# A change to a kernel

A Trainium2 kernel in raw Bass. Each change is traced through the code before it is run; then its result is given, and at the end why.

## The inputs

The reference program's inputs, by name, type and shape:

~~~text
x: float32 [8, 112, 256]
ctx_1024: float32 [8, 375, 256]
mask_SxS2_ik0: int32 [112, 375]
L0_attn_w_qkv: float32 [256, 768]
L0_attn_b_qkv: float32 [768]
L0_attn_w_out: float32 [256, 256]
L0_attn_b_out: float32 [256]
L0_xattn_Wq: float32 [256, 256]
L0_xattn_Wk: float32 [256, 256]
L0_xattn_Wv: float32 [256, 256]
L0_ffn_W1: float32 [1024, 256]
L0_ffn_b1: float32 [1024]
L0_ffn_W2: float32 [256, 1024]
L0_ffn_b2: float32 [256]
~~~

## The kernel

This version passes the check below. Parts that the changes do not touch are left out, as marked.

~~~python
from contextlib import ExitStack
import concourse.bass as bass
from concourse import mybir
ALU = mybir.AluOpType
ACT = mybir.ActivationFunctionType
AX = mybir.AxisListType
F32 = mybir.dt.float32
F32R = mybir.dt.float32r
BF16 = mybir.dt.bfloat16
I32 = mybir.dt.int32
B, S, D = 8, 112, 256
T = B * S
P = 128
KD = D // P
NH, DH = 16, 16
S2 = 375
CC, CP = 3, 125
F = 1024
FB = F // P
TC = 512
HALVES = 2
HB = B // HALVES
HT = HB * S
NG, GH = 4, 4
QUAD = 32
WARM, WARM_GAP = 30, 6
EDGE = S - 1 - 64
MAGIC = 0x5F3759DF
STRIDE, WINDOW = 32, 64
EPS = 1e-5
BIG = -1.0e30
PARTS = 3
QK = 6 * DH
QKM = QK + 2
Q_RUNS = [(0, 0, 3), (3, 0, 2), (5, 0, 1)]
K_RUNS = [(0, 0, 3), (3, 1, 2), (5, 2, 1)]
def build(nc, x, ctx_rows, ctx_cols, mask, w_qkv, b_qk, b_v, w_out, b_out, wq, wk, wv_t,
          w1_t, b1, w2_t, b2, eye, eye_b, k_ones, band, band_t, out):
    with ExitStack() as stack:
        def sb(name, shape, dt=F32, where=stack):
            return where.enter_context(nc.sbuf_tensor(name, shape, dt))
        def bank(name):
            return stack.enter_context(nc.psum_tensor(name, [P, 512], F32))
        def sem(name):
            return stack.enter_context(nc.semaphore(name))
# ... lines 46 to 56 left out
        bout_s = sb("bout_s", [S, D])
        b1_s = sb("b1_s", [P, FB])
        b2_s = sb("b2_s", [S, D])
        eye_s = sb("eye_s", [P, P])
# ... lines 61 to 93 left out
        w1_s = sb("w1_s", [P, KD, F])
        w2_s = sb("w2_s", [P, FB, D])
        w1_r = sb("w1_r", [P, KD, F], F32R)
        w2_r = sb("w2_r", [P, FB, D], F32R)
        wsum = sb("wsum", [P, 2, 4])
        thr = sb("thr", [P, 3, 2])
        low_s = sb("low_s", [P, 2, TC])
        with ExitStack() as first:
            wqkv_s = sb("wqkv_s", [P, KD, 3 * D], F32, first)
            wh_s = sb("wh_s", [P, KD, 3 * D], F32R, first)
            part_s = sb("part_s", [P, 4, PARTS, HT], BF16, first)
            rest_s = sb("rest_s", [P, 2, HT], F32, first)
        ctx_r = sb("ctx_r", [CP, B * CC, D])
        sc_s = sb("sc_s", [S, S2])
# ... lines 108 to 116 left out
            ctx_t = sb("ctx_t", [P, KD, B * S2], F32, early)
        xh_t = sb("xh_t", [P, KD, T], F32R)
        xl_t = sb("xl_t", [P, KD, T], F32R)
        h_s = sb("h_s", [P, 4, HT])
        hh_s = sb("hh_s", [P, FB, T], F32R)
        hl_s = sb("hl_s", [P, FB, T], F32R)
        parts_d = nc.dram_tensor("parts_d", (2, PARTS, P, 2, T), BF16, kind="Internal").ap()
        banks = [bank(f"bank{i}") for i in range(8)]
        def sems(names):
            return [sem(n) for n in names.split()]
        ld_eye, ld_x0, ld_x1, ld_qk, ld_v, ld_c, ld_wx = sems("ld_eye ld_x0 ld_x1 ld_qk ld_v ld_c ld_wx")
        ld_x = [ld_x0, ld_x1]
        ld_ctxt, ld_ctxr = sems("ld_ctxt0 ld_ctxt1 ld_ctxt2 ld_ctxt3"), sems("ld_ctxr0 ld_ctxr1 ld_ctxr2 ld_ctxr3")
        ld_w = sems("ld_w1 ld_w2")
        warm_ok, ones_ok, vones_ok, kones_ok, mask_ok, ovz_ok = sems("warm_ok ones_ok vones_ok kones_ok mask_ok ovz_ok")
        st_ok, mv_ok, var_ok, root_ok, xn_ok = sems("st_ok mv_ok var_ok root_ok xn_ok")
        wh_ok, wl_ok, xnl_ok = sems("wh_ok wl_ok xnl_ok")
        xnp_ok, xnt_ok, qkp_ok, p1_ok, r1_ok, p2_ok, p3_ok, vp_ok, v_ok, xb_ok = sems(
            "xnp_ok xnt_ok qkp_ok p1_ok r1_ok p2_ok p3_ok vp_ok v_ok xb_ok")
        pw_ok = sems("pw_ok0 pw_ok1 pw_ok2 pw_ok3")
        qk_ld = sems("qk_ld0 qk_ld1")
        wa_p, wa_ok, ws_ok, wsp_ok, thr_sum, thr_mean, thr_ok, low_ok, tern_ok = sems(
            "wa_p wa_ok ws_ok wsp_ok thr_sum thr_mean thr_ok low_ok tern_ok")
        s_ok, max_ok, mt_ok, sh_ok, sl_ok, shift_ld = sems("s_ok max_ok mt_ok sh_ok sl_ok shift_ld")
        woh_ok, wol_ok, otl_ok, ytl_ok = sems("woh_ok wol_ok otl_ok ytl_ok")
        st_p, exp_ok, pv_ok, ov_ok, op_ok, rec_ok, o_ok, otp_ok, ot_ok, ao_ok, x1_ok = sems(
            "st_p exp_ok pv_ok ov_ok op_ok rec_ok o_ok otp_ok ot_ok ao_ok x1_ok")
        xr_ok, xtp_ok, xt_ok, ttp_ok, tt_ok, s2_ok, sc_ok, nm2_ok, e2_ok, r2_ok = sems(
            "xr_ok xtp_ok xt_ok ttp_ok tt_ok s2_ok sc_ok nm2_ok e2_ok r2_ok")
        ptp_ok, pt_ok, yp_ok, yt_ok, co_ok, x2_ok = sems(
            "ptp_ok pt_ok yp_ok yt_ok co_ok x2_ok")
        x3p_ok, x3h_ok, x3l_ok, hp_ok, h_ok, hh_ok, hho_ok, hl_ok, f_ok, y2_ok, xb2_ok, st_out = sems(
            "x3p_ok x3h_ok x3l_ok hp_ok h_ok hh_ok hho_ok hl_ok f_ok y2_ok xb2_ok st_out")
        warm_s = x1_s[:, 0, :].bitcast(BF16)[:, 0:HT]
        def by_vector(h, f):
            return h == 1 and f % 2 == 1
        def after(eng, signal, count):
            if count > 0:
                eng.wait_ge(signal, count)
        V0, OV, OP, SMALL, AO = 4, 4, 5, 6, 7
        XT, TT, SC, YY, PT, CO = 0, 0, 1, 2, 3, 5
        HID = (6, 7)
        OUT = (4, 0, 1, 3)
        block = stack.enter_context(nc.Block())
        @block.sync
        def _(sp):
            for h in range(HALVES):
                sp.dma_start(x_s[:, HB * h:HB * h + HB, :],
                             x[HB * h:HB * h + HB].rearrange("b s d -> s b d")).then_inc(ld_x[h], 16)
                if h == 0:
                    sp.dma_start(wqkv_s[:, :, 0:2 * D],
                                 w_qkv[:, 0:2 * D].rearrange("(k p) e -> p k e", p=P)).then_inc(ld_qk, 16)
                    sp.dma_start(bqk_s[:], b_qk).then_inc(ld_qk, 16)
            sp.dma_start(wqkv_s[:, :, 2 * D:3 * D],
                         w_qkv[:, 2 * D:3 * D].rearrange("(k p) e -> p k e", p=P)).then_inc(ld_v, 16)
            sp.dma_start(bv_s[:], b_v.partition_broadcast(S)).then_inc(ld_v, 16)
            for dst, src in ((eyeb_s, eye_b), (band_s, band), (bandt_s, band_t), (mask_i, mask),
                             (bout_s, b_out.partition_broadcast(S)), (b2_s, b2.partition_broadcast(S)), (b1_s, b1)):
                sp.dma_start(dst[:], src).then_inc(ld_c, 16)
            sp.dma_start(k_st[QK:QKM].rearrange("p h t -> p (h t)"), k_ones).then_inc(kones_ok, 16)
            for w, src in ((wq_s, wq), (wk_s, wk), (wvt_s, wv_t), (wout_s, w_out)):
                sp.dma_start(w[:], src.rearrange("(k p) e -> p k e", p=P)).then_inc(ld_wx, 16)
            def stack_parts(h, side, i):
                for m in (2 * side, 2 * side + 1):
                    sp.wait_ge(pw_ok[m], 16 * (h + 1))
                dst, runs = ((q_st, Q_RUNS), (k_st, K_RUNS))[side]
                row, part, count = runs[i]
                toks = slice(HT * h, HT * h + HT)
                if side == 0:
                    src = parts_d[0, part:part + count, :, :, toks].rearrange("c (d g) k t -> (c d) (g k) t", d=DH)
                else:
                    src = parts_d[1, part, :, :, toks].rearrange(
                        "(d g) k t -> d (g k) t", d=DH).unsqueeze(0).to_broadcast([count, DH, NH, HT])
                sp.dma_start(dst[DH * row:DH * (row + count), :, toks], src).then_inc(qk_ld[h], 16)
            def parts_to_dram(n):
                h, m = n // 4, n % 4
                sp.wait_ge(p3_ok, n + 1)
                sp.dma_start(parts_d[m // 2, :, :, m % 2, HT * h:HT * h + HT].rearrange("c p t -> p c t"),
                             part_s[:, m]).then_inc(pw_ok[m], 16)
            for n in range(4):
# ... lines 197 to 202 left out
            for b in range(B):
                sp.wait_ge(sl_ok, b + 1)
                for r in range(2):
                    sp.dma_start(q_st[QK + r:QK + r + 1, :, S * b:S * b + S],
                                 shift[:, r, :]).then_inc(shift_ld, 16)
                for side, i in (((0, 0),), ((0, 1), (0, 2), (1, 0)), ((1, 1), (1, 2)))[b] if b < 3 else ():
                    stack_parts(1, side, i)
            for b in range(B):
                sp.wait_ge(y2_ok, b + 1)
                sp.dma_start(out[b], x_s[:, b, :]).then_inc(st_out, 16)
            sp.wait_ge(st_out, 16 * B)
        @block.gpsimd
        def _(pool):
            def ternary(i):
                pool.wait_ge(thr_ok, 2)
                w, t = ((w1_s, w1_r), (w2_s, w2_r))[i]
                wf = w[:].rearrange("p a b -> p (a b)")
                tf = t[:].rearrange("p a b -> p (a b)")
                for c in range(KD * F // TC):
                    n = KD * F // TC * i + c
                    sl = slice(TC * c, TC * c + TC)
                    after(pool, tern_ok, n - 1)
                    pool.tensor_scalar(low_s[:, c % 2, :], wf[:, sl], thr[:, 2, i:i + 1], None, ALU.is_lt).then_inc(low_ok, 1)
                    pool.tensor_scalar(wf[:, sl], wf[:, sl], thr[:, 1, i:i + 1], None, ALU.is_gt).then_inc(low_ok, 1)
                    pool.wait_ge(low_ok, 2 * n + 2)
                    pool.tensor_tensor(tf[:, sl], wf[:, sl], low_s[:, c % 2, :], ALU.subtract).then_inc(tern_ok, 1)
            pool.memset(warm_s, 0.0).then_inc(warm_ok, 1)
            pool.dma_start(eye_s[:], eye).then_inc(ld_eye, 16)
            for c in range(5):
                cols = slice(P * c, P * c + P) if c < 4 else slice(2 * D, 3 * D)
                pool.wait_ge(wh_ok, c + 1)
                pool.tensor_tensor(wl_s[:, :, cols], wqkv_s[:, :, cols], wh_s[:, :, cols].bitcast(F32),
                                   ALU.subtract).then_inc(wl_ok, 1)
            for n in range(8):
                pool.wait_ge(p2_ok, n + 1)
                pool.tensor_tensor(part_s[:, n % 4, 2, :], rest_s[:, n % 2, :], part_s[:, n % 4, 1, :],
                                   ALU.subtract).then_inc(p3_ok, 1)
                if n == 0:
                    pool.memset(ones_s[:], 1.0).then_inc(ones_ok, 1)
                    pool.memset(v_s[:, :, :, DH:DH + 1], 1.0).then_inc(vones_ok, 1)
            pool.wait_ge(woh_ok, 1)
            pool.tensor_tensor(wout_l[:], wout_s[:], wout_h[:].bitcast(F32), ALU.subtract).then_inc(wol_ok, 1)
            pool.wait_ge(ld_c, 16 * 7)
            pool.wait_ge(xn_ok, B)
# ... lines 247 to 249 left out
            pool.wait_ge(xnp_ok, 2 * KD)
            pool.tensor_tensor(wvt_l[:], wvt_s[:], wvt_h[:].bitcast(F32), ALU.subtract).then_inc(wol_ok, 1)
            def ctx_cols_load(c):
                cols = slice(2 * S2 * c, 2 * S2 * (c + 1))
                pool.dma_start(ctx_t[:, :, cols], ctx_cols[:, cols].rearrange("(k p) t -> p k t", p=P)).then_inc(ld_ctxt[c], 16)
            def ctx_rows_load(c):
                rows = slice(2 * CC * c, 2 * CC * (c + 1))
                pool.dma_start(ctx_r[:, rows, :],
                               ctx_rows.rearrange("(c p) d -> p c d", p=CP)[:, rows, :]).then_inc(ld_ctxr[c], 16)
            pool.wait_ge(shift_ld, 32 * 3)
            for k in range(KD):
                pool.dma_start(w1_s[:, k, :], w1_t[P * k:P * k + P, :]).then_inc(ld_w[0], 16)
            pool.wait_ge(shift_ld, 32 * 4)
            for k in range(KD):
                pool.dma_start(w2_s[:, FB // 2 * k:FB // 2 * (k + 1), :],
                               w2_t.rearrange("(k p) d -> p k d", p=P)[:, FB // 2 * k:FB // 2 * (k + 1), :]).then_inc(ld_w[1], 16)
            pool.wait_ge(qk_ld[1], 16 * (len(Q_RUNS) + len(K_RUNS)))
            pool.wait_ge(qkp_ok, 8)
            pool.wait_ge(vp_ok, B)
            ctx_cols_load(0)
            for c in range(HB):
                pool.wait_ge(shift_ld, 32 * (c + 5))
                if c + 1 < HB:
                    ctx_cols_load(c + 1)
                ctx_rows_load(c)
            pool.wait_ge(thr_sum, 1)
            pool.tensor_scalar(thr[:, 0, :], thr[:, 0, :], 1.0 / (F * D), 1e-8, ALU.mult, ALU.max).then_inc(thr_mean, 1)
            pool.wait_ge(thr_mean, 1)
            for j, c in ((1, 0.5), (2, -0.5)):
                pool.tensor_scalar(thr[:, j, :], thr[:, 0, :], c, None, ALU.mult).then_inc(thr_ok, 1)
            ternary(0)
            ternary(1)
            for b in range(B):
                pool.wait_ge(x2_ok, b + 1)
                pool.tensor_tensor(x_s[:, b, :], x1_s[:, b, :], b2_s[:], ALU.add).then_inc(xb2_ok, 1)
        @block.scalar
        def _(act):
            def wide(n, at=0):
                return banks[n][:, at:at + KD * S].rearrange("p (k s) -> p k s", k=KD)
            def rows_out(h):
                for k in range(KD):
                    act.wait_ge(xnp_ok, KD * h + k + 1)
                    act.copy(xnh_t[:, k, HT * h:HT * h + HT], banks[k][:, 0:HT]).then_inc(xnt_ok, 1)
            def first_part(n):
                act.wait_ge(qkp_ok, n + 1)
                after(act, pw_ok[n % 4], 16 * (n // 4))
                act.activation(part_s[:, n % 4, 0, :], banks[2 + n % 2][:, 0:HT], ACT.Identity,
                               bias=bqk_s[:, n % 4:n % 4 + 1]).then_inc(p1_ok, 1)
            def second_part(n):
                act.wait_ge(r1_ok, n + 1)
                act.copy(part_s[:, n % 4, 1, :], rest_s[:, n % 2, :]).then_inc(p2_ok, 1)
            for c in range(5):
                cols = slice(P * c, P * c + P) if c < 4 else slice(2 * D, 3 * D)
                act.wait_ge(*((ld_qk, 32) if c < 4 else (ld_v, 32)))
                act.copy(wh_s[:, :, cols], wqkv_s[:, :, cols]).then_inc(wh_ok, 1)
            rows_out(0)
            first_part(0)
            for n in range(1, 4):
                first_part(n)
                second_part(n - 1)
            second_part(3)
            rows_out(1)
            first_part(4)
            for n in range(5, 8):
                first_part(n)
# ... lines 315 to 320 left out
            def shift_high(b):
                act.wait_ge(mt_ok, b + 1)
                after(act, shift_ld, 32 * b)
                act.copy(shift[:, 0, :], banks[SMALL][0:NH, 0:S]).then_inc(sh_ok, 1)
            def values_out(b):
                act.wait_ge(pv_ok, NG * b + NG)
                after(act, op_ok, b)
                act.copy(ov_s[:], banks[OV][:, 0:NG * S].rearrange("p (g s) -> p g s", g=NG)).then_inc(ov_ok, 1)
            def probs(b, g):
                n = NG * b + g
                act.wait_ge(st_p, n + 1)
                after(act, pv_ok, n - 1)
                act.activation(pt_s[:, g % 2, :, :],
                               banks[2 + g % 2][0:S, 0:GH * S].rearrange("p (h s) -> p h s", h=GH),
                               ACT.Exp, scale=DH ** -0.5).then_inc(exp_ok, 1)
            def heads_out(b):
                act.wait_ge(otp_ok, b + 1)
                after(act, ao_ok, b)
                act.copy(ot_h[:], wide(SMALL)).then_inc(ot_ok, 1)
            def a_slot(b):
                if 0 <= b - 1 < B:
                    shift_high(b - 1)
                if 0 <= b - 3 < B:
                    values_out(b - 3)
                if 0 <= b - 2 < B:
                    probs(b - 2, 0)
                    probs(b - 2, 1)
                if 0 <= b - 3 < B:
                    heads_out(b - 3)
                if b == 3:
                    act.wait_ge(wol_ok, 1)
                    act.copy(wvt_h[:], wvt_s[:]).then_inc(woh_ok, 1)
                if 0 <= b - 2 < B:
                    probs(b - 2, 2)
                    probs(b - 2, 3)
            def norm_out(b):
                act.wait_ge(xtp_ok, b + 1)
                after(act, ttp_ok, b)
                act.copy(xt_s[:], wide(XT)).then_inc(xt_ok, 1)
            def query_out(b):
                act.wait_ge(ttp_ok, b + 1)
                after(act, s2_ok, b)
                act.copy(tt_s[:], wide(TT, KD * S)).then_inc(tt_ok, 1)
            def cross_probs(b):
                act.wait_ge(nm2_ok, b + 1)
                after(act, ptp_ok, b)
                after(act, r2_ok, b)
                act.activation(p2_s[:], sc_s[:], ACT.Exp, bias=red_s[:, 0:1],
                               accum_out=red_s[:, 1:2]).then_inc(e2_ok, 1)
            def probs_out(b):
                act.wait_ge(ptp_ok, b + 1)
                after(act, yp_ok, b)
                act.copy(p2t_s[:], banks[PT][0:CP, 0:CC * S].rearrange("p (c s) -> p c s", c=CC)).then_inc(pt_ok, 1)
            def context_out(b):
                act.wait_ge(yp_ok, b + 1)
                after(act, co_ok, b)
                act.copy(yt_h[:], wide(YY)).then_inc(yt_ok, 1)
            def x_slot(b):
                if 0 <= b - 1 < B:
                    probs_out(b - 1)
                if b + 1 < B:
                    norm_out(b + 1)
                if b < B:
                    cross_probs(b)
                if 0 <= b - 1 < B:
                    context_out(b - 1)
                if b + 1 < B:
                    query_out(b + 1)
            def ffn_in(h):
                for k in range(KD):
                    act.wait_ge(x3p_ok, KD * h + k + 1)
                    act.copy(xh_t[:, k, HT * h:HT * h + HT], banks[HID[k]][:, 0:HT]).then_inc(x3h_ok, 1)
            def ffn_hidden(h, f):
                n = FB * h + f
                act.wait_ge(hp_ok, n + 1)
                after(act, hl_ok, n - 3)
                act.activation(h_s[:, n % 4, :], banks[HID[n % 2]][:, 0:HT], ACT.Gelu,
                               bias=b1_s[:, f:f + 1]).then_inc(h_ok, 1)
                if f:
                    hidden_high(h, f - 1)
                if f == FB - 1:
                    hidden_high(h, f)
            def hidden_high(h, f):
                if not by_vector(h, f):
                    n = FB * h + f
                    act.wait_ge(h_ok, n + 1)
                    act.copy(hh_s[:, f, HT * h:HT * h + HT], h_s[:, n % 4, :]).then_inc(hh_ok, 1)
            for b in range(B):
                a_slot(b)
            shift_high(B - 1)
            values_out(B - 3)
            probs(B - 2, 0)
            probs(B - 2, 1)
            norm_out(0)
            heads_out(B - 3)
            probs(B - 2, 2)
            probs(B - 2, 3)
            query_out(0)
            values_out(B - 2)
            probs(B - 1, 0)
            probs(B - 1, 1)
            norm_out(1)
            cross_probs(0)
            heads_out(B - 2)
            probs(B - 1, 2)
            query_out(1)
            probs(B - 1, 3)
            values_out(B - 1)
            probs_out(0)
            norm_out(2)
            cross_probs(1)
            heads_out(B - 1)
            context_out(0)
            query_out(2)
            for b in range(2, B - 1):
                x_slot(b)
            act.wait_ge(ld_c, 16 * 7)
            probs_out(B - 2)
            ffn_in(0)
            cross_probs(B - 1)
            context_out(B - 2)
            act.wait_ge(s2_ok, B)
            ffn_hidden(0, 0)
            probs_out(B - 1)
            ffn_hidden(0, 1)
            ffn_hidden(0, 2)
            context_out(B - 1)
            for f in range(3, FB):
                ffn_hidden(0, f)
            ffn_in(1)
            for f in range(FB):
                ffn_hidden(1, f)
        @block.vector
        def _(dve):
            def row_stats(n, b):
                dve.bn_stats(stats[:, n, b, :], (x_s if n == 0 else x1_s)[:, b, :]).then_inc(st_ok, 1)
            def root_guess(n, h):
                cols = slice(HB * h, HB * h + HB)
                call = HALVES * n + h
                dve.wait_ge(st_ok, HB * (call + 1))
                for b in range(HB * h, HB * h + HB):
                    dve.bn_aggr(mv[:, n, b, :], stats[:, n, b, :]).then_inc(mv_ok, 1)
                dve.wait_ge(mv_ok, HB * (call + 1))
                v = var[:, n, cols]
                dve.tensor_scalar(v, mv[:, n, cols, 1], EPS, None, ALU.add).then_inc(var_ok, 1)
                dve.wait_ge(var_ok, call + 1)
                dve.tensor_scalar(root[:, n, 0, cols].bitcast(I32), v.bitcast(I32), -0.5, float(MAGIC),
                                  ALU.mult, ALU.add).then_inc(root_ok, 1)
            def newton_step(n, h, i):
                cols = slice(HB * h, HB * h + HB)
                v, y, done = var[:, n, cols], root[:, n, i, cols], 10 * (HALVES * n + h) + 3 * i
                dve.wait_ge(root_ok, done + 1)
                dve.tensor_tensor(tmp[:, 0, cols], y, y, ALU.mult).then_inc(root_ok, 1)
                dve.wait_ge(root_ok, done + 2)
                dve.scalar_tensor_tensor(tmp[:, 1, cols], tmp[:, 0, cols], -0.5, v,
                                         ALU.mult, ALU.mult).then_inc(root_ok, 1)
                dve.wait_ge(root_ok, done + 3)
                dve.scalar_tensor_tensor(root[:, n, i + 1, cols], tmp[:, 1, cols], 1.5, y,
                                         ALU.add, ALU.mult).then_inc(root_ok, 1)
            def inverse_root(n, h):
                root_guess(n, h)
                for i in range(3):
                    newton_step(n, h, i)
                dve.wait_ge(root_ok, 10 * (HALVES * n + h + 1))
            def normalize(dst, n, b, signal):
                dve.tensor_scalar(dst, (x_s if n == 0 else x1_s)[:, b, :], mv[:, n, b, 0:1], root[:, n, 3, b:b + 1],
                                  ALU.subtract, ALU.mult).then_inc(signal, 1)
            def remainder(n):
                dve.wait_ge(p1_ok, n + 1)
                after(dve, p3_ok, n - 1)
                dve.scalar_tensor_tensor(rest_s[:, n % 2, :], banks[2 + n % 2][:, 0:HT], bqk_s[:, n % 4:n % 4 + 1],
                                         part_s[:, n % 4, 0, :], ALU.add, ALU.subtract).then_inc(r1_ok, 1)
            def rows_low(h):
                for k in range(KD):
                    dve.wait_ge(xnt_ok, KD * h + k + 1)
                    dve.tensor_tensor(xnl_t[:, k, HT * h:HT * h + HT], banks[k][:, 0:HT],
                                      xnh_t[:, k, HT * h:HT * h + HT].bitcast(F32), ALU.subtract).then_inc(xnl_ok, 1)
            def add_value_bias(b):
                dve.wait_ge(ld_v, 32)
                dve.wait_ge(vp_ok, b + 1)
                dve.tensor_tensor(v_s[:, b, :, 0:DH],
                                  banks[V0 + b % 4][0:S, 0:D].rearrange("p (h d) -> p h d", h=NH),
                                  bv_s[:].rearrange("p (h d) -> p h d", h=NH), ALU.add).then_inc(v_ok, 1)
            dve.wait_ge(ld_x[0], 16)
            for b in range(HB):
                row_stats(0, b)
            inverse_root(0, 0)
            for b in range(HB):
                normalize(xn_s[:, b, :], 0, b, xn_ok)
            dve.wait_ge(ld_x[1], 16)
            for b in range(HB, B):
                row_stats(0, b)
            rows_low(0)
            root_guess(0, 1)
            newton_step(0, 1, 0)
            remainder(0)
            newton_step(0, 1, 1)
            remainder(1)
            newton_step(0, 1, 2)
            dve.wait_ge(root_ok, 10 * HALVES)
            normalize(xn_s[:, 4, :], 0, 4, xn_ok)
# ... lines 522 to 531 left out
            for n in range(4, 8):
                remainder(n)
            for b in range(HB, B):
                add_value_bias(b)
            def weight_sum(i, k):
                dve.wait_ge(ld_w[i], 32)
                n = KD * F // 4
                w = (w1_s, w2_s)[i]
                dve.tensor_reduce(wsum[:, i, k:k + 1], w[:].rearrange("p a b -> p (a b)")[:, n * k:n * k + n],
                                  AX.X, ALU.add, apply_absolute_value=True).then_inc(ws_ok, 1)
            def weight_totals():
                dve.wait_ge(wsp_ok, 1)
                dve.tensor_reduce(thr[:, 0, :], banks[AO][:, 0:8].rearrange("p (i k) -> p i k", k=4),
                                  AX.X, ALU.add).then_inc(thr_sum, 1)
            def low_part(low, high, bank_n, done, n, signal):
                dve.wait_ge(done, n + 1)
                dve.tensor_tensor(low[:], banks[bank_n][:, 0:KD * S].rearrange("p (k s) -> p k s", k=KD),
                                  high[:].bitcast(F32), ALU.subtract).then_inc(signal, 1)
            def clear_values_bank():
                dve.wait_ge(v_ok, B)
                dve.memset(banks[OV][:, 0:NG * S], 0.0).then_inc(ovz_ok, 1)
            def cross_mask():
                dve.wait_ge(ld_c, 16 * 7)
                dve.tensor_scalar(mask_s, mask_i[:], 0.0, BIG, ALU.is_equal, ALU.mult).then_inc(mask_ok, 1)
            def shift_low(b):
                dve.wait_ge(sh_ok, b + 1)
                dve.tensor_tensor(shift[:, 1, :], banks[SMALL][0:NH, 0:S], shift[:, 0, :], ALU.subtract).then_inc(sl_ok, 1)
            def row_max(b, g):
                dve.wait_ge(s_ok, NG * b + g + 1)
                if g == 0:
                    after(dve, mt_ok, b)
                dve.tensor_reduce(nmax[:, GH * g:GH * g + GH],
                                  banks[g % 2][0:S, 0:GH * S].rearrange("p (h s) -> p h s", h=GH),
                                  AX.X, ALU.max, negate=True).then_inc(max_ok, 1)
            def divide(b):
                dve.wait_ge(op_ok, b + 1)
                after(dve, otp_ok, b)
                o = banks[OP][0:S, :].rearrange("p (h d) -> p h d", d=QUAD)
                dve.reciprocal(rec_s[:], o[:, :, DH]).then_inc(rec_ok, 1)
                dve.wait_ge(rec_ok, b + 1)
                dve.tensor_tensor(o_s[:].rearrange("p (h d) -> p h d", h=NH), o[:, :, 0:DH],
                                  rec_s[:].unsqueeze(2).to_broadcast([S, NH, DH]), ALU.mult).then_inc(o_ok, 1)
            def heads_low(b):
                after(dve, ao_ok, b)
                low_part(ot_l, ot_h, SMALL, ot_ok, b, otl_ok)
            def context_low(b):
                after(dve, co_ok, b)
                low_part(yt_l, yt_h, YY, yt_ok, b, ytl_ok)
            def residual(b):
                dve.wait_ge(ao_ok, b + 1)
                dve.wait_ge(xb_ok, b + 1)
                dve.tensor_tensor(x1_s[:, b, :], banks[AO][0:S, 0:D], x_s[:, b, :], ALU.add).then_inc(x1_ok, 1)
                dve.wait_ge(x1_ok, b + 1)
                row_stats(1, b)
            def a_slot(b):
                if 0 <= b - 1 < B:
                    shift_low(b - 1)
                if b == B - 1:
                    weight_sum(1, 3)
                if b < B:
                    row_max(b, 0)
                if 0 <= b - 3 < B:
                    divide(b - 3)
                if b < B:
                    for g in range(1, NG):
                        row_max(b, g)
                        if b == 1 and g == 1:
                            clear_values_bank()
                        if 0 <= 3 * (b - 4) + g - 3 < 8 - (b == B - 1):
                            weight_sum((3 * (b - 4) + g - 3) // 4, (3 * (b - 4) + g - 3) % 4)
                        if 0 <= b - 3 and g == 2:
                            heads_low(b - 3)
                        if b == B - 1:
                            if g == 1:
                                root_guess(1, 0)
                            newton_step(1, 0, g - 1)
                if 0 <= b - 3 < B:
                    residual(b - 3)
            def norm_rows(b):
                after(dve, xtp_ok, b)
                normalize(xr_s[:], 1, b, xr_ok)
            def cross_max(b):
                dve.wait_ge(s2_ok, b + 1)
                after(dve, e2_ok, b)
                dve.scalar_tensor_tensor(sc_s[:], banks[SC][0:S, 0:S2], D ** -0.5, mask_s,
                                         ALU.mult, ALU.add).then_inc(sc_ok, 1)
                dve.wait_ge(sc_ok, b + 1)
                dve.tensor_reduce(red_s[:, 0:1], sc_s[:], AX.X, ALU.max, negate=True).then_inc(nm2_ok, 1)
            def cross_reciprocal(b):
                dve.wait_ge(e2_ok, b + 1)
                after(dve, x2_ok, b - 1)
                dve.reciprocal(rec2_s[:, b % 2:b % 2 + 1], red_s[:, 1:2]).then_inc(r2_ok, 1)
            def cross_residual(b):
                dve.wait_ge(co_ok, b + 1)
                dve.wait_ge(r2_ok, b + 1)
                dve.scalar_tensor_tensor(x1_s[:, b, :], banks[CO][0:S, 0:D], rec2_s[:, b % 2:b % 2 + 1],
                                         x1_s[:, b, :], ALU.mult, ALU.add).then_inc(x2_ok, 1)
                dve.wait_ge(x2_ok, b + 1)
                row_stats(2, b)
            def ffn_norm(b):
                dve.wait_ge(root_ok, 10 * (2 * HALVES + b // HB + 1))
                normalize(xn_s[:, b, :], 2, b, xn_ok)
            def ffn_in(h):
                for k in range(KD):
                    dve.wait_ge(x3h_ok, KD * h + k + 1)
                    dve.tensor_tensor(xl_t[:, k, HT * h:HT * h + HT], banks[HID[k]][:, 0:HT],
                                      xh_t[:, k, HT * h:HT * h + HT].bitcast(F32), ALU.subtract).then_inc(x3l_ok, 1)
            def ffn_hidden(h, f):
                n = FB * h + f
                toks = slice(HT * h, HT * h + HT)
                if by_vector(h, f):
                    dve.wait_ge(h_ok, n + 1)
                    dve.tensor_copy(hh_s[:, f, toks], h_s[:, n % 4, :]).then_inc(hho_ok, 1)
                    dve.wait_ge(hho_ok, f // 2 + 1)
                else:
                    dve.wait_ge(hh_ok, f + 1 if h == 0 else FB + f // 2 + 1)
                dve.tensor_tensor(hl_s[:, f, toks], h_s[:, n % 4, :], hh_s[:, f, toks].bitcast(F32),
                                  ALU.subtract).then_inc(hl_ok, 1)
            def ffn_out(b):
                dve.wait_ge(f_ok, b + 1)
                dve.wait_ge(xb2_ok, b + 1)
                dve.tensor_tensor(x_s[:, b, :], banks[OUT[b % 4]][0:S, 0:D], x_s[:, b, :], ALU.add).then_inc(y2_ok, 1)
            for b in range(B):
                a_slot(b)
            dve.wait_ge(root_ok, 10 * (HALVES + 1))
            norm_rows(0)
            shift_low(B - 1)
            divide(B - 3)
            cross_mask()
            weight_totals()
            norm_rows(1)
            heads_low(B - 3)
            residual(B - 3)
            divide(B - 2)
            cross_max(0)
            cross_reciprocal(0)
            norm_rows(2)
            heads_low(B - 2)
            residual(B - 2)
            divide(B - 1)
            cross_max(1)
            norm_rows(3)
            heads_low(B - 1)
            cross_reciprocal(1)
            context_low(0)
            residual(B - 1)
            cross_residual(0)
            root_guess(1, 1)
            cross_max(2)
            newton_step(1, 1, 0)
            cross_reciprocal(2)
            newton_step(1, 1, 1)
            context_low(1)
            newton_step(1, 1, 2)
            dve.wait_ge(root_ok, 10 * 2 * HALVES)
            norm_rows(4)
            cross_residual(1)
            for b in (3, 4):
                cross_max(b)
                norm_rows(b + 2)
                cross_reciprocal(b)
                context_low(b - 1)
                cross_residual(b - 1)
            cross_max(5)
            root_guess(2, 0)
            norm_rows(7)
            cross_reciprocal(5)
            newton_step(2, 0, 0)
            context_low(4)
            newton_step(2, 0, 1)
            cross_residual(4)
            dve.wait_ge(xnp_ok, 4)
            cross_max(6)
            newton_step(2, 0, 2)
            ffn_norm(0)
            cross_reciprocal(6)
            ffn_norm(1)
            context_low(5)
            ffn_norm(2)
            cross_residual(5)
            ffn_norm(3)
            cross_max(7)
            ffn_in(0)
            cross_reciprocal(7)
            context_low(6)
            cross_residual(6)
            for f in range(2):
                ffn_hidden(0, f)
            context_low(7)
            cross_residual(7)
            root_guess(2, 1)
            for f in range(2, 5):
                ffn_hidden(0, f)
                newton_step(2, 1, f - 2)
            for f in range(5, FB):
                ffn_hidden(0, f)
                ffn_norm(f - 1)
            ffn_norm(7)
            ffn_in(1)
            for f in range(FB):
                if f == 2:
                    ffn_out(2)
                if f == 0:
                    ffn_out(0)
                    ffn_out(1)
                ffn_hidden(1, f)
            for b in range(HB - 1, B):
                ffn_out(b)
        @block.tensor
        def _(pe):
            def rows_to_columns(h, first, signal, to=(0, 1)):
                for k in range(KD):
                    for i in range(HB):
                        pe.wait_ge(xn_ok, first + HB * h + i + 1)
                        if first == 0:
                            after(pe, xnl_ok, KD * h)
                        mm = pe.transpose(banks[to[k]][:, S * i:S * i + S],
                                          xn_s[:, HB * h + i, P * k:P * k + P], eye_s[0:S, 0:S])
                    mm.then_inc(signal, 1)
            def split_over_k(out, lhs, rhs):
                for k in range(KD):
                    mm = pe.matmul(out, lhs(k), rhs(k), start=(k == 0), stop=(k == KD - 1))
                return mm
            def exact_product(out, left, right, late, late_low=None):
                products = ((0, 0), (1, 0), (0, 1)) if late == "right" else ((0, 0), (0, 1), (1, 0))
                for i, (a, b) in enumerate(products):
                    if i == 2 and late_low:
                        pe.wait_ge(*late_low)
                    for k in range(KD):
                        mm = pe.matmul(out, left[a](k), right[b](k), start=(i == 0 and k == 0),
                                       stop=(i == 2 and k == KD - 1))
                return mm
            def both(high, low, a, b):
                return [lambda k: high[:, k, a:b], lambda k: low[:, k, a:b]]
            def query_key_block(n):
                h, m = n // 4, n % 4
                after(pe, r1_ok, n - 1)
                pe.wait_ge(wh_ok, m + 1)
                pe.wait_ge(wl_ok, m + 1)
                exact_product(banks[2 + n % 2][:, 0:HT], both(wh_s, wl_s, P * m, P * m + P),
                              both(xnh_t, xnl_t, HT * h, HT * h + HT), "right",
                              (xnl_ok, KD * (h + 1))).then_inc(qkp_ok, 1)
            def value_rows(b):
                after(pe, v_ok, b - 3)
                pe.wait_ge(wh_ok, 5)
                pe.wait_ge(wl_ok, 5)
                exact_product(banks[V0 + b % 4][0:S, 0:D], both(xnh_t, xnl_t, S * b, S * b + S),
                              both(wh_s, wl_s, 2 * D, 3 * D), "left",
                              (xnl_ok, KD * (b // HB + 1))).then_inc(vp_ok, 1)
            def keep_warm(count):
                for _ in range(count):
                    pe.matmul(banks[AO][:, 0:HT], warm_s[:, 0:P], warm_s, start=True, stop=True)
            pe.wait_ge(warm_ok, 1)
            keep_warm(WARM)
# ... lines 786 to 796 left out
            for n in range(4, 8):
                query_key_block(n)
            for b in range(HB, B):
                value_rows(b)
            def query_key_weights(m):
                split_over_k(banks[m][:, 0:D], lambda k: wq_s[:, k, P * m:P * m + P],
                             lambda k: wk_s[:, k, :]).then_inc(wa_p, 1)
# ... lines 804 to 809 left out
            def masked_scores(bank, mask, left, right, toks, g, deep, signal):
                s = banks[bank][0:S, 0:GH * S]
                for i in range(GH):
                    pe.matmul(s[:, S * i:S * i + S], left[0:deep, GH * g + i, toks], right[0:deep, GH * g + i, toks],
                              start=(i == 0), stop=False)
                heads = s.rearrange("p (h s) -> p h s", h=GH)
                for a in (0, S - EDGE):
                    mm = pe.matmul(heads[:, :, a:a + EDGE], eyeb_s[0:S, 0:S],
                                   mask[:, a:a + EDGE].unsqueeze(1).to_broadcast([S, GH, EDGE]), start=False, stop=(a > 0))
                mm.then_inc(signal, 1)
            def scores(b, g):
                after(pe, max_ok, NG * b + g - 1)
                masked_scores(g % 2, band_s, q_st, k_st, slice(S * b, S * b + S), g, QK, s_ok)
            def scores_t(b, g):
                if g == 0:
                    pe.wait_ge(shift_ld, 32 * (b + 1))
                after(pe, exp_ok, NG * b + g - 1)
                masked_scores(2 + g % 2, bandt_s, k_st, q_st, slice(S * b, S * b + S), g, QKM, st_p)
            def values(b, g):
                pe.wait_ge(exp_ok, NG * b + g + 1)
                if g == 0:
                    after(pe, ov_ok, b)
                for i in range(GH):
                    mm = pe.matmul(banks[OV][QUAD * i:QUAD * i + DH + 1, S * g:S * g + S], v_s[:, b, GH * g + i, :],
                                   pt_s[:, g % 2, i, :], start=True, stop=True)
                mm.then_inc(pv_ok, 1)
            def values_to_rows(b):
                pe.wait_ge(ov_ok, b + 1)
                after(pe, o_ok, b)
                for g in range(NG):
                    mm = pe.transpose(banks[OP][0:S, P * g:P * g + P], ov_s[:, g, :], eye_s[:])
                mm.then_inc(op_ok, 1)
            def heads_to_columns(b):
                pe.wait_ge(o_ok, b + 1)
                pe.wait_ge(sl_ok, min(B, b + 3))
                for k in range(KD):
                    mm = pe.transpose(banks[SMALL][:, S * k:S * k + S], o_s[:, P * k:P * k + P], eye_s[0:S, 0:S])
                mm.then_inc(otp_ok, 1)
            def max_to_columns(b):
                pe.wait_ge(max_ok, NG * b + NG)
                after(pe, sl_ok, b)
                after(pe, otl_ok, b - 2)
                pe.transpose(banks[SMALL][0:NH, 0:S], nmax[:], eye_s[0:S, 0:S]).then_inc(mt_ok, 1)
            def project(b):
                pe.wait_ge(ot_ok, b + 1)
                after(pe, x1_ok, b)
                pe.wait_ge(wol_ok, 1)
                exact_product(banks[AO][0:S, 0:D], both(ot_h, ot_l, 0, S), both(wout_h, wout_l, 0, D), "left",
                              (otl_ok, b + 1)).then_inc(ao_ok, 1)
            def weight_sums():
                pe.wait_ge(ws_ok, 8)
                pe.wait_ge(ones_ok, 1)
                pe.wait_ge(x1_ok, 5)
                pe.matmul(banks[AO][:, 0:8], ones_s[:], wsum[:].rearrange("p a b -> p (a b)"),
                          start=True, stop=True).then_inc(wsp_ok, 1)
            def a_slot(b):
                for g in range(NG):
                    if b < B:
                        scores(b, g)
                    if b < 2:
                        keep_warm(1)
                    if 0 <= b - 2 < B:
                        scores_t(b - 2, g)
                        if g:
                            if b == 2 and g == 1:
                                pe.wait_ge(ovz_ok, 1)
                                pe.wait_ge(vones_ok, 1)
                            values(b - 2, g - 1)
                    if 0 <= b - 3 < B:
                        if g == 0:
                            values_to_rows(b - 3)
                        if g == 1:
                            heads_to_columns(b - 3)
                        if g == 3:
                            project(b - 3)
                if 0 <= b - 2 < B:
                    values(b - 2, NG - 1)
                if b < B:
                    max_to_columns(b)
            def norm_to_columns(b):
                pe.wait_ge(xr_ok, b + 1)
                after(pe, tt_ok, b)
                for k in range(KD):
                    mm = pe.transpose(banks[XT][:, S * k:S * k + S], xr_s[:, P * k:P * k + P], eye_s[0:S, 0:S])
                mm.then_inc(xtp_ok, 1)
            def queries(b):
                pe.wait_ge(xt_ok, b + 1)
                for m in range(KD):
                    mm = split_over_k(banks[TT][:, S * (KD + m):S * (KD + m + 1)], lambda k: wa_s[:, k, P * m:P * m + P],
                                      lambda k: xt_s[:, k, :])
                mm.then_inc(ttp_ok, 1)
            def cross_scores(b):
                pe.wait_ge(tt_ok, b + 1)
                pe.wait_ge(ld_ctxt[b // 2], 16)
                after(pe, sc_ok, b)
                split_over_k(banks[SC][0:S, 0:S2], lambda k: tt_s[:, k, :],
                             lambda k: ctx_t[:, k, S2 * b:S2 * b + S2]).then_inc(s2_ok, 1)
            def probs_to_columns(b):
                pe.wait_ge(e2_ok, b + 1)
                after(pe, pt_ok, b)
                for c in range(CC):
                    mm = pe.transpose(banks[PT][0:CP, S * c:S * c + S], p2_s[:, CP * c:CP * c + CP], eye_s[0:S, 0:S])
                mm.then_inc(ptp_ok, 1)
            def weighted_context(b):
                pe.wait_ge(pt_ok, b + 1)
                pe.wait_ge(ld_ctxr[b // 2], 16)
                after(pe, ytl_ok, b)
                for m in range(KD):
                    for c in range(CC):
                        mm = pe.matmul(banks[YY][:, S * m:S * m + S], ctx_r[:, b * CC + c, P * m:P * m + P],
                                       p2t_s[:, c, :], start=(c == 0), stop=(c == CC - 1))
                mm.then_inc(yp_ok, 1)
            def cross_project(b):
                pe.wait_ge(yt_ok, b + 1)
                after(pe, x2_ok, b)
                pe.wait_ge(wol_ok, 2)
                exact_product(banks[CO][0:S, 0:D], both(yt_h, yt_l, 0, S), both(wvt_h, wvt_l, 0, D), "left",
                              (ytl_ok, b + 1)).then_inc(co_ok, 1)
            def x_slot(b):
                if 0 <= b - 1 < B:
                    probs_to_columns(b - 1)
                if b < B:
                    cross_scores(b)
                if b + 1 < B:
                    norm_to_columns(b + 1)
                if 0 <= b - 1 < B:
                    weighted_context(b - 1)
                if b + 1 < B:
                    queries(b + 1)
                if 0 <= b - 1 < B:
                    cross_project(b - 1)
            def ffn_in(h):
                after(pe, h_ok, FB * h)
                rows_to_columns(h, B, x3p_ok, HID)
            def ffn_hidden(h, f):
                n = FB * h + f
                if f == 0:
                    pe.wait_ge(x3l_ok, KD * h + KD)
                after(pe, h_ok, n - 1)
                for k in range(KD):
                    for j, part in enumerate((xh_t, xl_t)):
                        mm = pe.matmul(banks[HID[n % 2]][:, 0:HT], w1_r[:, k, P * f:P * f + P],
                                       part[:, k, HT * h:HT * h + HT], start=(k == 0 and j == 0),
                                       stop=(k == KD - 1 and j == 1))
                mm.then_inc(hp_ok, 1)
            def ffn_out(b):
                after(pe, y2_ok, b - 3)
                for f in range(FB):
                    pe.wait_ge(hl_ok, FB * (b // HB) + f + 1)
                    for j, part in enumerate((hh_s, hl_s)):
                        mm = pe.matmul(banks[OUT[b % 4]][0:S, 0:D], part[:, f, S * b:S * b + S], w2_r[:, f, :],
                                       start=(f == 0 and j == 0), stop=(f == FB - 1 and j == 1))
                mm.then_inc(f_ok, 1)
            pe.wait_ge(ld_c, 16 * 7)
            pe.wait_ge(kones_ok, 16)
            pe.wait_ge(wa_ok, KD)
            pe.wait_ge(r1_ok, 8)
            for b in range(B):
                if b % HB == 0:
                    pe.wait_ge(qk_ld[b // HB], 16 * (len(Q_RUNS) + len(K_RUNS)))
                a_slot(b)
            scores_t(B - 2, 0)
            values_to_rows(B - 3)
            weight_sums()
            scores_t(B - 2, 1)
            values(B - 2, 0)
            norm_to_columns(0)
            heads_to_columns(B - 3)
            scores_t(B - 2, 2)
            values(B - 2, 1)
            scores_t(B - 2, 3)
            values(B - 2, 2)
            pe.wait_ge(thr_sum, 1)
            project(B - 3)
            queries(0)
            values(B - 2, 3)
            scores_t(B - 1, 0)
            values_to_rows(B - 2)
            cross_scores(0)
            scores_t(B - 1, 1)
# ... lines 990 to 1016 left out
            pe.wait_ge(tern_ok, KD * F // TC)
            ffn_hidden(0, 0)
            cross_project(B - 2)
            ffn_hidden(0, 1)
            probs_to_columns(B - 1)
            ffn_hidden(0, 2)
            weighted_context(B - 1)
            ffn_hidden(0, 3)
            cross_project(B - 1)
            for f in range(4, FB):
                ffn_hidden(0, f)
            pe.wait_ge(tern_ok, 2 * KD * F // TC)
            pe.wait_ge(tt_ok, B)
# ... lines 1030 to 1033 left out
            ffn_out(1)
            ffn_hidden(1, 0)
            ffn_hidden(1, 1)
            ffn_out(2)
            for f in range(2, FB):
                ffn_hidden(1, f)
            for b in range(HB - 1, B):
                ffn_out(b)
def kernel(**inputs):
# ... lines 1043 to 1045 left out
    def rows(a):
        return np.ascontiguousarray(a)
# ... lines 1048 to 1056 left out
    arrays = {
# ... lines 1058 to 1069 left out
        "w1_t": rows(np.asarray(inputs["L0_ffn_W1"]).T),
        "b1": rows(np.asarray(inputs["L0_ffn_b1"]).reshape(FB, P).T),
        "w2_t": rows(np.asarray(inputs["L0_ffn_W2"]).T),
        "b2": rows(inputs["L0_ffn_b2"]),
# ... lines 1074 to 1080 left out
    aps = {name: nc.dram_tensor(name, a.shape, mybir.dt.from_np(a.dtype), kind="ExternalInput").ap()
           for name, a in arrays.items()}
    out = nc.dram_tensor("out", (B, S, D), F32, kind="ExternalOutput").ap()
# ... lines 1084 to 1086 left out
~~~

## The check

Each version is built for the chip and then run in the instruction-level simulator with its race detector on. The run must end, and the outputs must be finite and agree with the reference within bounds. A version can fail by a data race, a semaphore race, a deadlock, NaN or inf, wrong values, a read of memory that it has not written, or a refusal by the build. The simulator fills memory that was never written with NaN and refuses most reads of bytes that still belong to an earlier tile. The race detector takes semaphore waits and drains, with what follows from them, as order. Queue order serves between TensorE's matmuls and transposes, except in the row-tile case below; on another engine it does not order a compute instruction's write after an earlier compute instruction's read, whatever the distance. It also counts as data races, when nothing orders them, two engines on one PSUM bank and 32-partition quadrant, reads included; two matmuls from different row tiles of one tiling mode into one bank and quadrant; and two Pool instructions in which different Q7 cores both read or both write the same 16 partitions, the cores being counted from each operand's start partition. A wait on an engine's compute instruction covers its earlier compute instructions. Most reads of SBUF or PSUM bytes last written under another tensor's name are refused, padding included.

## Change 1, to the kernel above

~~~diff
--- before.py
+++ after.py
@@ -145,17 +145,24 @@
             "xr_ok xtp_ok xt_ok ttp_ok tt_ok s2_ok sc_ok nm2_ok e2_ok r2_ok")
         ptp_ok, pt_ok, yp_ok, yt_ok, co_ok, x2_ok = sems(
             "ptp_ok pt_ok yp_ok yt_ok co_ok x2_ok")
-        x3p_ok, x3h_ok, x3l_ok, hp_ok, h_ok, hh_ok, hho_ok, hl_ok, f_ok, y2_ok, xb2_ok, st_out = sems(
-            "x3p_ok x3h_ok x3l_ok hp_ok h_ok hh_ok hho_ok hl_ok f_ok y2_ok xb2_ok st_out")
+        x3p_ok, x3h_ok, x3l_ok, hp_ok, h_ok, hh_ok, hho_ok, hl_ok, hlp_ok, f_ok, y2_ok, xb2_ok, st_out = sems(
+            "x3p_ok x3h_ok x3l_ok hp_ok h_ok hh_ok hho_ok hl_ok hlp_ok f_ok y2_ok xb2_ok st_out")
         warm_s = x1_s[:, 0, :].bitcast(BF16)[:, 0:HT]
         def by_vector(h, f):
             return h == 1 and f % 2 == 1
+        def wait_low(eng, n):
+            if n in POOL_LOW:
+                eng.wait_ge(hlp_ok, POOL_LOW.index(n) + 1)
+            else:
+                eng.wait_ge(hl_ok, n + 1 - sum(m < n for m in POOL_LOW))
         def after(eng, signal, count):
             if count > 0:
                 eng.wait_ge(signal, count)
         V0, OV, OP, SMALL, AO = 4, 4, 5, 6, 7
         XT, TT, SC, YY, PT, CO = 0, 0, 1, 2, 3, 5
         HID = (6, 7)
+        SUM_STEPS = [(4, 3), (5, 0), (5, 1), (5, 2), (5, 3), (6, 1), (6, 2), (6, 3)]
+        POOL_LOW = (2, 4)
         OUT = (4, 0, 1, 3)
         block = stack.enter_context(nc.Block())
         @block.sync
@@ -280,6 +287,11 @@
             ternary(0)
             ternary(1)
             for b in range(B):
+                if b == B - 1:
+                    for n in POOL_LOW:
+                        pool.wait_ge(hh_ok, n + 1)
+                        pool.tensor_tensor(hl_s[:, n, 0:HT], h_s[:, n % 4, :], hh_s[:, n, 0:HT].bitcast(F32),
+                                           ALU.subtract).then_inc(hlp_ok, 1)
                 pool.wait_ge(x2_ok, b + 1)
                 pool.tensor_tensor(x_s[:, b, :], x1_s[:, b, :], b2_s[:], ALU.add).then_inc(xb2_ok, 1)
         @block.scalar
@@ -393,7 +405,8 @@
             def ffn_hidden(h, f):
                 n = FB * h + f
                 act.wait_ge(hp_ok, n + 1)
-                after(act, hl_ok, n - 3)
+                if n >= 4:
+                    wait_low(act, n - 4)
                 act.activation(h_s[:, n % 4, :], banks[HID[n % 2]][:, 0:HT], ACT.Gelu,
                                bias=b1_s[:, f:f + 1]).then_inc(h_ok, 1)
                 if f:
@@ -429,8 +442,8 @@
             probs_out(0)
             norm_out(2)
             cross_probs(1)
+            context_out(0)
             heads_out(B - 1)
-            context_out(0)
             query_out(2)
             for b in range(2, B - 1):
                 x_slot(b)
@@ -586,8 +599,6 @@
             def a_slot(b):
                 if 0 <= b - 1 < B:
                     shift_low(b - 1)
-                if b == B - 1:
-                    weight_sum(1, 3)
                 if b < B:
                     row_max(b, 0)
                 if 0 <= b - 3 < B:
@@ -597,9 +608,9 @@
                         row_max(b, g)
                         if b == 1 and g == 1:
                             clear_values_bank()
-                        if 0 <= 3 * (b - 4) + g - 3 < 8 - (b == B - 1):
-                            weight_sum((3 * (b - 4) + g - 3) // 4, (3 * (b - 4) + g - 3) % 4)
-                        if 0 <= b - 3 and g == 2:
+                        if (b, g) in SUM_STEPS:
+                            weight_sum(*divmod(SUM_STEPS.index((b, g)), 4))
+                        if b >= 3 and g == 2:
                             heads_low(b - 3)
                         if b == B - 1:
                             if g == 1:
@@ -653,9 +664,9 @@
                 dve.tensor_tensor(x_s[:, b, :], banks[OUT[b % 4]][0:S, 0:D], x_s[:, b, :], ALU.add).then_inc(y2_ok, 1)
             for b in range(B):
                 a_slot(b)
+            shift_low(B - 1)
             dve.wait_ge(root_ok, 10 * (HALVES + 1))
             norm_rows(0)
-            shift_low(B - 1)
             divide(B - 3)
             cross_mask()
             weight_totals()
@@ -676,8 +687,8 @@
             context_low(0)
             residual(B - 1)
             cross_residual(0)
+            cross_max(2)
             root_guess(1, 1)
-            cross_max(2)
             newton_step(1, 1, 0)
             cross_reciprocal(2)
             newton_step(1, 1, 1)
@@ -696,8 +707,8 @@
             root_guess(2, 0)
             norm_rows(7)
             cross_reciprocal(5)
+            context_low(4)
             newton_step(2, 0, 0)
-            context_low(4)
             newton_step(2, 0, 1)
             cross_residual(4)
             dve.wait_ge(xnp_ok, 4)
@@ -720,12 +731,16 @@
             context_low(7)
             cross_residual(7)
             root_guess(2, 1)
-            for f in range(2, 5):
-                ffn_hidden(0, f)
-                newton_step(2, 1, f - 2)
-            for f in range(5, FB):
-                ffn_hidden(0, f)
-                ffn_norm(f - 1)
+            newton_step(2, 1, 0)
+            ffn_hidden(0, 3)
+            newton_step(2, 1, 1)
+            ffn_hidden(0, 5)
+            newton_step(2, 1, 2)
+            ffn_norm(4)
+            ffn_hidden(0, 6)
+            ffn_norm(5)
+            ffn_hidden(0, 7)
+            ffn_norm(6)
             ffn_norm(7)
             ffn_in(1)
             for f in range(FB):
@@ -955,7 +970,7 @@
             def ffn_out(b):
                 after(pe, y2_ok, b - 3)
                 for f in range(FB):
-                    pe.wait_ge(hl_ok, FB * (b // HB) + f + 1)
+                    wait_low(pe, FB * (b // HB) + f)
                     for j, part in enumerate((hh_s, hl_s)):
                         mm = pe.matmul(banks[OUT[b % 4]][0:S, 0:D], part[:, f, S * b:S * b + S], w2_r[:, f, :],
                                        start=(f == 0 and j == 0), stop=(f == FB - 1 and j == 1))
~~~

### Trace

1. The diff, hunk by hunk.
 - Semaphores: `hlp_ok` is added. `wait_low`, `SUM_STEPS` (eight pairs) and `POOL_LOW = (2, 4)` are new.
 - Pool tail: at `b == B - 1`, two `tensor_tensor` calls read `h_s` and `hh_s`, write `hl_s[:, 2]` and `hl_s[:, 4]` and increment `hlp_ok`.
 - ACT `ffn_hidden`: `after(act, hl_ok, n - 3)` becomes `wait_low(act, n - 4)`.
 - ACT schedule: `context_out(0)` moves before `heads_out(B - 1)`.
 - DVE `a_slot`: the separate `weight_sum(1, 3)` goes, the arithmetic condition becomes membership of `SUM_STEPS`, and the `heads_low` test is respelled. Touches `wsum`, `ws_ok`.
 - DVE schedule: `shift_low(B - 1)`, `cross_max(2)` and `context_low(4)` move up.
 - DVE FFN: the half-0 order becomes 3, 5, 6, 7 after 0, 1, with the Newton steps and norms interleaved. Touches `hl_ok`, `root_ok`, `xn_ok`.
 - PE `ffn_out`: waits through `wait_low`.

2. `hl_ok` numbering. Does `n + 1 - sum(m < n for m in POOL_LOW)` match the DVE order 0, 1, 3, 5, 6, 7, then 8 to 15? n=1 gives 2. n=3 gives 4-1=3, the third increment. n=5 gives 6-2=4, the fourth. n=7 gives 6. n=8 gives 7, and n=15 gives 14, the last. Every count names the right write. On the Pool side n=2 gives 1 and n=4 gives 2 in `hlp_ok`, the order of the Pool loop.

3. Reuse of `h_s`. ACT n=6 overwrites slot 2, whose readers for n=2 are ACT's own copy and Pool. Pool waits `hh_ok` 3, which the copy increments, then increments `hlp_ok` to 1, which ACT awaits. Both readers are therefore ordered. n=8 overwrites slot 0, last read for n=4; `hlp_ok` 2 covers it in the same way. n=10 overwrites slot 2, last read for n=6, and `hl_ok` 5 is the DVE increment for 6. n=4 and n=5 wait `hl_ok` 1 and 2. No reuse is left open.

4. Pool operands. All are SBUF, full 128 partitions starting at 0, so each Q7 core keeps to its own partitions. `hl_s` is F32R, like the Pool output `w1_r` in `ternary`, and the F32 view of `hh_s` has the form used for `wh_s`. ACT writes `h_s` and `hh_s` under those names before `hh_ok` reaches 3 or 5. The hl_s bytes may reuse an earlier scope, whose lines are partly left out. ACT's `act.wait_ge(s2_ok, B)` precedes its hidden work, and Pool already holds `x2_ok` 7 from DVE, so the printed late users of those bytes are ordered first. PE reads columns 2 and 4 after `wait_low`.

5. Could the Pool work make a cycle with the half-0 hidden blocks? Pool needs `x2_ok` 7 from `cross_residual(6)`, placed before DVE's `ffn_hidden(0, 0)`; its PE input, `cross_project(6)`, follows PE block 0. `hh_ok` 3 comes in ACT's block 3, `hh_ok` 5 in block 5. ACT block 6 needs `hlp_ok` 1, which needs only block 3. DVE's `ffn_hidden(0, 5)` needs `hh_ok` 6, from ACT block 6; ACT block 7 needs `hl_ok` 3, issued by DVE before that. Nothing points back.

6. Newton order in half 1 of norm 2: `root_guess(2, 1)`, steps 0, 1, 2, then `ffn_norm(4)` waiting `root_ok` 10·(4+1+1)=60. Six calls of ten increments give 60. This closes.

7. `SUM_STEPS`. Before the change, `3 * (b - 4) + g - 3` gave index 0 at (4,3), 1 to 3 at (5,1) to (5,3), and 4 to 6 at (6,1) to (6,3). Index 7 fell at (7,1) but was excluded by `8 - (b == B - 1)`, and the separate `weight_sum(1, 3)` supplied it. That is seven plus one, eight `ws_ok` increments.

8. Does the new list also yield eight? The membership test sits inside `for g in range(1, NG):`, so g takes only 1, 2, 3. At b=4: g=1 and 2 miss, g=3 hits index 0, `weight_sum(0, 0)`. At b=5: g=1 hits index 2, `weight_sum(0, 2)`; g=2 hits index 3, `weight_sum(0, 3)`; g=3 hits index 4, `weight_sum(1, 0)`. At b=6: g=1, 2, 3 hit indices 5, 6, 7, `weight_sum(1, 1)` to `weight_sum(1, 3)`. At b=7 nothing hits. The pair (5, 0), index 1, is never tested, because `row_max(b, 0)` stands alone above the loop with no membership test beside it.

9. Is `weight_sum(0, 1)` called elsewhere? The tail after `for b in range(B): a_slot(b)` goes to `shift_low`, `norm_rows`, `divide`, `cross_mask`, `weight_totals`, with no `weight_sum`. The left-out DVE lines precede the definition of `weight_sum`. Seven calls remain, each with one `.then_inc(ws_ok, 1)`, so `ws_ok` stops at 7 and `wsum[:, 0, 1]` stays unwritten.

10. Who waits? PE runs `weight_sums()` after `values_to_rows(B - 3)`, and its first line is `pe.wait_ge(ws_ok, 8)`. With a maximum of 7 it never passes, so the matmul that would read the unwritten column never issues. PE executes its stream in order, so everything behind, `scores_t(B - 2, 1)` included, is stuck. DVE then stops in `weight_totals` at `dve.wait_ge(wsp_ok, 1)`, Pool at `pool.wait_ge(thr_sum, 1)`, ACT at `st_p` or a later wait, SP at `y2_ok`. The Trainium skill's page on debugging hangs lists an unsatisfiable set of semaphore waits as a usual cause.

11. Remaining places. `shift_low(B - 1)` needs only `sh_ok` 8, from ACT's `shift_high(B - 1)`, at the head of ACT's tail, fed by PE's `max_to_columns(B - 1)`, all before the stall. `heads_low` under `b >= 3` is the same test. `context_out(0)`, `cross_max(2)` and `context_low(4)` lie after the stall, and their PE order is partly left out; no judgement on them is needed.

12. Weighing. The new Pool writes, the riskiest accesses, are closed by `wait_low`. The missing eighth increment is certain on every schedule and is met before the moved late work, and the wait precedes the read of the unwritten `wsum` column, so a NaN or unwritten read is not met first. The forecast is a hang on `ws_ok`.

Verdict before the run: it deadlocks (chance of passing: 2 in 100).

### Result

The version deadlocked.

~~~text
DeadlockException: Deadlock detected!
simulate(): machine quiescent with 19 timeline(s) still parked — deadlock:
  core 0 I-1055: parked on SemWait { wait: SyncWait { sync_type: semaphore, id: 150, ant_name: Some("wsp_ok"), wait_mode: sem_ge_imm, wait_value: Some(1), wait_reg: None }, receive_overhead_ns: 7 }
  core 0 I-147: parked on SemWait { wait: SyncWait { sync_type: semaphore, id: 203, ant_name: Some("y2_ok"), wait_mode: sem_ge_imm, wait_value: Some(1), wait_reg: None }, receive_overhead_ns: 0 }
  core 0 I-2315: parked on SemWait { wait: SyncWait { sync_type: semaphore, id: 149, ant_name: Some("ws_ok"), wait_mode: sem_ge_imm, wait_value: Some(8), wait_reg: None }, receive_overhead_ns: 12 }
  core 0 I-232: parked on SemWait { wait: SyncWait { sync_type: semaphore, id: 151, ant_name: Some("thr_sum"), wait_mode: sem_ge_imm, wait_value: Some(1), wait_reg: None }, receive_overhead_ns: 35 }
[cut]
~~~

## Trying a fix

Steps 8 to 10 found it. PE's I-2315 is parked on `ws_ok` at 8, which ends at 7; DVE's I-1055 on `wsp_ok`, Pool's I-232 on `thr_sum` and SP's I-147 on `y2_ok` follow. The message is cut. Testing `SUM_STEPS` beside `row_max(b, 0)` keeps the listed schedule.

~~~diff
--- before.py
+++ after.py
@@ -602,4 +602,6 @@
                 if b < B:
                     row_max(b, 0)
+                    if (b, 0) in SUM_STEPS:
+                        weight_sum(*divmod(SUM_STEPS.index((b, 0)), 4))
                 if 0 <= b - 3 < B:
                     divide(b - 3)
~~~

`weight_sum(0, 1)` now runs at (5, 0), so all eight columns of `wsum` are written and `ws_ok` reaches 8. Its wait on `ld_w[0]` was already met by `weight_sum(0, 0)` at (4, 3), so it adds no cycle. The remaining risk is what the deadlock hid: `context_out(0)` ahead of `heads_out(B - 1)` against a partly left-out PE order, and Pool's writes to `hl_s`. The printed waits favour a pass. Chance of passing: 87 in 100.

The patched version passed the check.

The run confirms that the eighth `ws_ok` increment was the fault and that nothing the deadlock hid fails the check; the patched version was not run on a chip. The patch cures the fault by supplying the missing `weight_sum(0, 1)` and gives up no part of the change. A free pair inside the loop, such as (7, 1) in place of (5, 0), would likely do too. No run tested the Pool writes or the moved calls alone.

## Why change 1 failed

The rule is the code's own: `pe.wait_ge(ws_ok, 8)` needs one increment from each of eight `weight_sum` calls, and a pair in `SUM_STEPS` yields a call only where the code tests it. The earlier kernel reached eight with seven calls from its arithmetic condition plus a separate `weight_sum(1, 3)` at `b == B - 1`; the change removed both.

A chip would be harmed too: the debugging page gives an unsatisfiable set of semaphore waits as a usual cause of hangs (chip not run).

The trace in hindsight. Step 8 decided it, and steps 9 and 10 carried it to the wait.

Step 5 is false in "needs only block 3": Pool reaches its `hh_ok` wait after `ternary(0)`, `ternary(1)` and `x2_ok` 7, as that step itself says of `x2_ok`. No cycle follows from this.

Steps 4 and 11 touched on left-out lines, and step 11 left the moved late calls unjudged. The patched version keeps the Pool writes and the moved calls, so its pass settles those doubts for the check, not for the chip.

To carry over. When an arithmetic condition is replaced by a list of loop-index pairs, check each pair against the range of the loop that encloses the test, and recount the increments against the wait they must meet.
